# A change to a kernel

A Trainium2 kernel in raw Bass. Each change is traced through the code before it is run; then its result is given, and at the end why.

## The inputs

From the reference program:

~~~python
kernel_name = 'mk_seq_postln_d1_jaxref_r8_c4c50a'
~~~

The reference program's inputs, by name, type and shape:

~~~text
L0_attn_x: float32 [2, 1024, 256]
L0_attn_w_aq: float32 [4, 4, 256, 128]
L0_attn_w_ak: float32 [4, 256, 128]
L0_attn_w_av: float32 [4, 256, 128]
L0_attn_w_ao: float32 [4, 4, 128, 256]
L0_ffn_gate_w: float32 [256, 64]
L0_ffn_bias: float32 [64]
L0_ffn_w_gate: float32 [64, 256, 96]
L0_ffn_w_up: float32 [64, 256, 96]
L0_ffn_w_down: float32 [64, 96, 256]
L0_ffn_ws_gate: float32 [256, 96]
L0_ffn_ws_up: float32 [256, 96]
L0_ffn_ws_down: float32 [96, 256]
~~~

## The kernel

This version passes the check below. Parts that the changes do not touch are left out, as marked.

~~~python
from contextlib import ExitStack
import numpy as np
import concourse.bass as bass
from concourse import mybir
ALU = mybir.AluOpType
ACT = mybir.ActivationFunctionType
AX_X = mybir.AxisListType.X
F32 = mybir.dt.float32
F32R = mybir.dt.float32r
BF16 = mybir.dt.bfloat16
U32 = mybir.dt.uint32
P = 128
B, T, M = 2, 1024, 256
G, H, D = 4, 4, 128
NT = T // P
TILES = B * NT
MC = M // P
HD = H * D
NEG = -1e30
EPS = 1e-5
E, K, F = 64, 6, 96
EG, KG = 8, 4
# ... lines 23 to 25 left out
HOMES = 28
# ... lines 27 to 32 left out
HALF = P // 2
# ... lines 34 to 37 left out
W_AT, T_AT, ROW = M, M + E, M + E + 4
FAR = 1.0e5
ABOVE, GONE = 1e30, -3e38
SLOTS = E * HALF
UNITS = TILES * G
HEADS = UNITS * H
PTB = 3
# ... lines 45 to 76 stand in the diff
    (("rtr",), -1, (9, 9, 9, 9)),
    (("shared",), -1, (9, 9, 9, 9)),
    (("pick", 0), -1, (11, 10, 10, 10)),
    (("ht",), -1, (11, 11, 11, 11)),
    (("pick", 1), -1, (11, 12, 11, 12)),
    (("sd",), -1, (12, 12, 12, 12)),
    (("pick", 2), -1, (12, 12, 12, 12)),
    (("pick", 3), -1, (12, 13, 13, 13)),
# ... lines 85 to 91 stand in the diff
        u, j = waiting.pop(0)
        seq.append(("pv", u, j))
        if j == blocks(u) - 1:
            seq.append(("omul", u))
    def lagging(n):
        u, h = divmod(n, H)
        for j in range(-(-h * blocks(u) // H), -(-(h + 1) * blocks(u) // H)):
            seq.append(("ptrans", u, j))
            waiting.append((u, j))
            if len(waiting) > LAG:
                product()
            yield j
    def drain(below):
        while waiting and waiting[0][0] < below:
            product()
    def misc(i, at):
        out = []
        for step, ahead, heads in BETWEEN:
# ... lines 110 to 143 stand in the diff
    p = TILES - 1
    seq += [("pick", p - 1, 6), ("pick", p - 1, 7), ("count", p - 1), ("place", p - 1)]
    for m in range(HEADS - late, HEADS):
        for _ in lagging(m):
            pass
    drain(UNITS)
# ... lines 150 to 169 stand in the diff
assert [s[1:] for s in SEQ if s[0] == "qkt"] == list(ROPE_AT)
def build(nc, x, w_aq, w_ak, w_av, w_ao, gate_w, bias, w_gate, w_up, w_down, ws_gate, ws_up, ws_down,
# ... lines 172 to 177 stand in the diff
    with ExitStack() as ctx:
        def sb(name, shape, dt, where=ctx):
            return where.enter_context(nc.sbuf_tensor(name, shape, dt))
        def sem(name):
            return ctx.enter_context(nc.semaphore(name))
        ident = sb("ident", [P, P], F32)
# ... lines 184 to 194 left out
        bias_sb = sb("bias_sb", [P, E], F32)
        blank = sb("blank", [P, ROW], F32)
        token = sb("token", [P, 1], F32)
        taken = sb("taken", [P, E], BF16)
        wr_hi = sb("wr_hi", [P, MC, 256], F32R)
        wr_lo = sb("wr_lo", [P, MC, 256], F32R)
# ... lines 201 to 257 stand in the diff
        exp = ExitStack()
        wexp = sb("wexp", [P, HOMES, 2 * 2 * MC * F + 2 * M], F32, exp)
        srow = sb("srow", [P, PAIRS, ROW], F32, exp)
        sxt = sb("sxt", [P, 2, MC, P], F32, exp)
        gsig = sb("gsig", [P, 2, F], F32, exp)
        gact = sb("gact", [P, 2, F], F32, exp)
# ... lines 264 to 278 left out
        s_ps = ctx.enter_context(nc.psum_tensor("s_ps", [P, 2, T], F32))
        o_ps = ctx.enter_context(nc.psum_tensor("o_ps", [P, 512], F32))
        ring = ctx.enter_context(nc.psum_tensor("ring", [P, RING, 512], F32))
# ... lines 282 to 285 left out
        wo_loaded = sem("wo_loaded")
# ... lines 287 to 291 left out
        wlo_ready = [sem(f"wlo_ready{n}") for n in range(6)]
        wmisc_hi_ready = sem("wmisc_hi_ready")
        wmisc_lo_ready = sem("wmisc_lo_ready")
        picked = sem("picked")
        hid_e_ready = sem("hid_e_ready")
        htr_ready = sem("htr_ready")
        blank_stored = sem("blank_stored")
# ... lines 299 to 311 stand in the diff
        ptrans_ready = sem("ptrans_ready")
        pv_done = sem("pv_done")
        inv_ready = sem("inv_ready")
# ... lines 315 to 317 left out
        attn_ready = sem("attn_ready")
        var_ready = sem("var_ready")
# ... lines 320 to 335 left out
        experts_loaded = [sem(f"experts_loaded{n}") for n in range(HOMES)]
# ... lines 337 to 360 left out
        def scores_used(n):
            few = blocks(n // H) <= 4 and (n < 2 or blocks((n - 2) // H) <= 4)
            return n - 3 if few else n - 1
        GATE_UP = 2 * 2 * MC * F
        def gate_up_weights(n, e, c):
            return wexp[:, n % HOMES, 0:GATE_UP].rearrange("p (e a c f) -> p e a c f", e=2, a=2, c=MC)[:, e, :, c, :]
        def down_weights(n, e):
# ... lines 368 to 380 stand in the diff
            eng.wait_ge(ring_read[r], turn + 1)
# ... lines 382 to 388 stand in the diff
            if n > 0:
                eng.wait_ge(semaphore, n)
        def x_bank(n):
            return s_ps[:, 0, n % 2 * 512:n % 2 * 512 + MC * P]
        def gate_bank(n):
            return s_ps[:, 1, n % 2 * 512:n % 2 * 512 + 2 * F]
# ... lines 395 to 398 left out
        def sum_rows(c):
            if c % 2 == 1:
                return fsum[:, c, 0, :]
            return (ring[:, 0, :], ring[:, 1, :], ring[:, 2, :], o_ps[:, :])[c // 2]
        table_rows = sums.rearrange("(a r) m -> r a m", a=TABLES)
        token_rows = [sums[a * TABLE:a * TABLE + TOKENS, :].rearrange("(p c r) m -> p c (r m)", p=P, c=FINAL)
                      for a in range(TABLES)]
# ... lines 406 to 413 stand in the diff
                src = {"K": w_ak, "V": w_av}.get(name)
                src = w_aq[name] if src is None else src
                sp.dma_start(w_raw[:, n, :].rearrange("p (h y) -> p h y", h=H),
                             src.rearrange("h (p c) d -> p h (c d)", c=MC)).then_inc(w_loaded[n], 16)
                if n == 0:
                    sp.dma_start(cos_sb[:, :, :], rope_cos.rearrange("(n p) d -> p n d", p=P)
                                 ).then_inc(table_loaded, 16)
                    sp.dma_start(sin_sb[:, :, :], rope_sin.rearrange("(n p) d -> p n d", p=P)
                                 ).then_inc(table_loaded, 16)
            sp.dma_start(raw_r[:, :, 0:E], gate_w.rearrange("(p c) e -> p c e", c=MC)).then_inc(wr_loaded, 16)
            sp.dma_start(raw_r[:, :, E:E + F], ws_gate.rearrange("(p c) e -> p c e", c=MC)).then_inc(wr_loaded, 16)
            sp.dma_start(raw_r[:, :, E + F:], ws_up.rearrange("(p c) e -> p c e", c=MC)).then_inc(wr_loaded, 16)
            sp.dma_start(raw_d, ws_down).then_inc(wsd_loaded, 16)
# ... lines 427 to 437 stand in the diff
                    dst = wexp[:, k, 0:GATE_UP].rearrange("p (e a y) -> p e a y", e=2, a=2)[:, :, a, :]
                    sp.dma_start(dst, w[2 * n:2 * n + 2, :, :].rearrange("e (p c) f -> p e (c f)", c=MC)
                                 ).then_inc(experts_loaded[k], 16)
                sp.dma_start(wexp[0:F, k, GATE_UP:].rearrange("f (e m) -> f e m", e=2),
# ... lines 442 to 452 stand in the diff
                             ).then_inc(experts_blank, 16)
            bytes_of_home = (GATE_UP + 2 * M) * 4
            sp.dma_start(table_rows[TOKENS:, :, :],
# ... lines 456 to 468 stand in the diff
                    sp.wait_ge(inv_ready, u + 1)
                    used(sp, inv_loaded[u % 2], 16 * (u // 2))
                    for a in range(P // 32):
                        sp.dma_start(inverses[u % 2, :].rearrange("(h a q) -> a h q", h=H, q=32)[a, :, :],
                                     inv_t[32 * a:32 * a + H, u % 2, :]).then_inc(inv_stored, 16)
                    sp.wait_ge(inv_stored, 64 * (u + 1))
                    used(sp, o_ready, u - 1)
# ... lines 476 to 500 stand in the diff
                load_pair(n)
            for n in range(TURNS):
                sp.wait_ge(erow_sent[n], 16 * (PAIRS // TURNS))
            for c in range(FINAL):
                for a in range(TABLES):
                    sp.dma_start(fsum[:, c, a, :], token_rows[a][:, c, :]).then_inc(fsum_loaded[c], 16)
            for c in range(FINAL):
                sp.wait_ge(fout_ready, PER_ROW * (c + 1))
                sp.dma_start(out_rows[:, c, :], fout[:, c, :]).then_inc(out_stored, 16)
            sp.wait_ge(out_stored, 16 * FINAL)
        @block.gpsimd
        def _(pool):
            own = [0]
            def link(ins):
                own[0] += 1
                ins.then_inc(pool_own, 1)
                pool.wait_ge(pool_own, own[0])
# ... lines 518 to 522 left out
            pool.memset(blank[:, T_AT:T_AT + 1], FAR).then_inc(const_ready, 1)
# ... lines 524 to 542 left out
            link(pool.iota(spare[:, :], pattern=[[0, 1]], base=TOKENS, channel_multiplier=1,
                           allow_small_or_imprecise_dtypes=True))
            pool.iota(token[:, :], pattern=[[0, 1]], base=-P, channel_multiplier=1,
                      allow_small_or_imprecise_dtypes=True).then_inc(const_ready, 1)
            for s in SEQ:
# ... lines 548 to 564 stand in the diff
                if s[0] == "place":
                    i = s[1]
                    if i == 0:
                        pool.wait_ge(blank_stored, 16)
                    pool.wait_ge(placed, i + 1)
                    for k in range(K):
# ... lines 571 to 574 left out
            pool.wait_ge(experts_blank, 16 * (TILES + 1))
            pool.wait_ge(z_stored, 16 * TILES)
# ... lines 577 to 585 left out
            for c in range(FINAL):
                pool.wait_ge(fvar_ready, c + 1)
                pool.tensor_tensor(frs[:, c, :], fve[:, c, :], minus_half[:, :].to_broadcast([P, PER_ROW]), ALU.pow
                                   ).then_inc(frs_ready, 1)
        @block.scalar
# ... lines 591 to 596 stand in the diff
                    act.wait_ge(w_loaded[n], 16)
                    split(w_hi_f[:, n, :], w_raw[:, n, :]).then_inc(whi_ready[n], 1)
                if s == MISC_AT:
                    act.wait_ge(wr_loaded, 48)
                    split(wr_hi[:, :, :], raw_r).then_inc(wmisc_hi_ready, 1)
                    act.wait_ge(wsd_loaded, 16)
                    split(wsd_hi[:, :], raw_d).then_inc(wmisc_hi_ready, 1)
# ... lines 604 to 645 stand in the diff
                    act.activation(probs[:, u % 2, h, 0:blocks(u) * P], s_ps[:, n % 2, score_cols(n)], ACT.Exp,
                                   bias=neg_max[:, n % 8:n % 8 + 1],
                                   accum_out=row_sum[:, u % 2, h:h + 1]).then_inc(probs_ready, 1)
                if kind == "ptrans":
                    n = PT_AT[s[1:]]
                    act.wait_ge(ptrans_ready, n + 1)
                    if n >= PTB:
                        act.wait_ge(pv_done, n - PTB + 1)
# ... lines 654 to 660 left out
                if kind == "rtr":
# ... lines 662 to 664 left out
                    act.activation(sig[:, :], bank(s)[:, 0:E + F], ACT.Exp, scale=-1.0).then_inc(exp_ready, 1)
                if kind == "ht":
# ... lines 667 to 669 left out
                    split(ht_hi[:, :], bank(s)[0:F, 0:P]).then_inc(ht_hi_ready, 1)
            act.wait_ge(attention_left, 1)
            act.activation(act_cell[:, :], minus_half[:, :], ACT.Sigmoid)
            act.wait_ge(z_stored, 16 * TILES)
            for n in range(2):
                act.wait_ge(scattered[n], 8 * K * TILES)
# ... lines 676 to 681 left out
            def slots_in(n):
                act.wait_ge(st_ready, n + 1)
                used(act, gu_ready, n - 1)
                act.activation(sxt[:, n % 2, :, :], x_bank(n).rearrange("p (c s) -> p c s", c=MC),
                               ACT.Copy).then_inc(sxt_ready, 1)
            def gate_sig(n):
                act.wait_ge(gu_ready, n + 1)
                used(act, hid_e_ready, n - 1)
                act.activation(gsig[:, n % 2, :], gate_bank(n)[:, 0:F], ACT.Sigmoid).then_inc(gsig_ready, 1)
# ... lines 691 to 708 left out
            for c in range(FINAL):
                act.wait_ge(nmr_ready, c + 1)
                for r in range(PER_ROW):
                    cols = slice(r * M, (r + 1) * M)
                    act.activation(fout[:, c, cols], sum_rows(c)[:, cols], ACT.Identity, bias=nmr[:, c, r:r + 1],
                                   scale=frs[:, c, r:r + 1]).then_inc(fout_ready, 1)
        @block.tensor
        def _(pe):
            def begin(step):
# ... lines 718 to 729 stand in the diff
                    pe.wait_ge(x_loaded[i % XB], 16 * (i // XB + 1))
                    xc = x_sb[:, i % XB, :].rearrange("t (p c) -> t c p", c=MC)
                    for c in range(MC):
                        ins = pe.transpose(bank(s)[:, c * P:(c + 1) * P], xc[:, c, :], ident[:, :])
                    ins.then_inc(xt_ready, 1)
                if kind == "proj":
                    i, name = s[1:]
                    n = BLOCKS.index(name)
                    read(pe, ("xt", i))
# ... lines 739 to 764 stand in the diff
                        last = e == width
                        for qp, kp in PASSES:
                            pe.matmul(s_ps[:, n % 2, c + a:c + e], q[qp], k[kp][:, a:e],
                                      start=(qp == kp == 0), stop=(qp == 1 and not last))
                        if last:
                            ins = pe.matmul(s_ps[:, n % 2, c + e - P:c + e], ident_bf[:, :], causal_bf[:, :],
                                            start=False, stop=True)
                    ins.then_inc(scores_ready, 1)
                if kind == "ptrans":
# ... lines 774 to 778 left out
                    ins.then_inc(ptrans_ready, 1)
                if kind == "pv":
                    u, j = s[1:]
                    (i, g), n = divmod(u, G), PT_AT[s[1:]]
                    read(pe, ("ptrans", u, j))
                    if g == 0 and j == blocks(u) - 1:
# ... lines 785 to 791 stand in the diff
                    pe.wait_ge(wo_loaded, 16)
                    for h in range(G * H):
                        if h % H == 0:
                            pe.wait_ge(o_ready, G * i + h // H + 1)
                        ins = pe.matmul(bank(s)[:, 0:M], ot[:, h // H, (h % H) * P:(h % H + 1) * P], wo[:, h, :],
                                        start=(h == 0), stop=(h == G * H - 1))
                    ins.then_inc(attn_ready, 1)
# ... lines 799 to 805 left out
                if kind == "rtr":
                    read(pe, ("x1t", s[1]))
                    pe.wait_ge(wmisc_lo_ready, 2)
# ... lines 809 to 814 left out
                if kind == "ht":
                    read(pe, ("rtr", s[1]))
                    pe.transpose(bank(s)[0:F, 0:P], hid[:, :], ident[:, :]).then_inc(ht_ready, 1)
# ... lines 818 to 837 left out
            def gate_up(n):
                pe.wait_ge(experts_loaded[n % HOMES], 48 * (n // HOMES + 1))
# ... lines 840 to 847 left out
            def hidden_t(n):
                pe.wait_ge(hid_e_ready, n + 1)
                used(pe, hid_t_ready, n - 1)
                pe.transpose(hidden_bank(n), hid_e[:, n % 2, :], ident[:, :]).then_inc(htr_ready, 1)
# ... lines 852 to 878 left out
        def _(dve):
            def low(lo, raw, hi):
                return dve.tensor_tensor(lo, raw, hi.bitcast(F32), ALU.subtract)
# ... lines 882 to 893 left out
            for s in SEQ:
                for name in LOW_AT.get(s, []):
                    n = BLOCKS.index(name)
                    dve.wait_ge(whi_ready[n], 1)
                    low(w_lo_f[:, n, :], w_raw[:, n, :], w_hi_f[:, n, :]).then_inc(wlo_ready[n], 1)
                if s == MISC_AT:
                    dve.wait_ge(wmisc_hi_ready, 2)
                    low(wr_lo[:, :, :], raw_r, wr_hi[:, :, :]).then_inc(wmisc_lo_ready, 1)
                    low(wsd_lo[:, :], raw_d, wsd_hi[:, :]).then_inc(wmisc_lo_ready, 1)
                    dve.wait_ge(wmisc_lo_ready, 2)
# ... lines 904 to 933 stand in the diff
                    dve.wait_ge(scores_ready, n + 1)
                    dve.tensor_reduce(neg_max[:, n % 8:n % 8 + 1], s_ps[:, n % 2, score_cols(n)], AX_X, ALU.max,
                                      negate=True).then_inc(max_ready, 1)
                if kind == "ptrans" and s[2] == 0:
# ... lines 938 to 941 left out
                    dve.transpose(inv_t[:, u % 2, :], inv_sum[:, u % 2, :]).then_inc(inv_ready, 1)
                if kind == "omul":
# ... lines 944 to 946 left out
                    dve.wait_ge(pv_done, PT_AT[(u, blocks(u) - 1)] + 1)
                    if i >= 1:
                        dve.wait_ge(attn_ready, i)
                    dve.tensor_tensor(ot[:, g, :], o_ps[:, :], inv_row[:, u % 2, :], ALU.mult).then_inc(o_ready, 1)
# ... lines 951 to 957 stand in the diff
                    dve.tensor_scalar(var_eps[:, :], mean_var[:, 1:2], EPS, None, ALU.add).then_inc(var_ready, 1)
                if kind == "norm":
                    i = s[1]
                    dve.wait_ge(rstd_ready, i + 1)
                    if i >= 2:
                        dve.wait_ge(scattered[i % 2], 16 * K * (i // 2))
                    dve.tensor_scalar(row[:, i % 2, 0:M], y_sb[:, :], mean_var[:, 0:1], rstd[:, 0:1],
                                      ALU.subtract, ALU.mult).then_inc(x1_ready, 1)
# ... lines 966 to 977 left out
                if kind == "shared":
                    rtr = ("rtr", s[1])
# ... lines 980 to 1042 left out
            dve.wait_ge(placed, TILES)
            dve.tensor_copy(dve_cell[:, :], slot8[:, 0:1]).then_inc(attention_left, 1)
            links[0] = 0
            def step(ins):
# ... lines 1047 to 1077 left out
            def add(ins):
# ... lines 1079 to 1085 left out
            def spread(c):
# ... lines 1087 to 1092 left out
                dve.tensor_scalar(fve[:, c, :], fmv[:, c, :, 1], EPS, None, ALU.add).then_inc(fvar_ready, 1)
# ... lines 1094 to 1112 left out
def kernel(**inputs):
# ... lines 1114 to 1119 left out
    for name, a in [(n, np.ascontiguousarray(inputs[n])) for n in _INS] + [("rope_cos", cos), ("rope_sin", sin)]:
        arrays[f"in_{name}_dram"] = a
        args.append(nc.dram_tensor(f"in_{name}_dram", a.shape, _mybir.dt.from_np(a.dtype), kind="ExternalInput").ap())
    args.append(nc.dram_tensor("out_0_dram", (B, T, M), F32, kind="ExternalOutput").ap())
# ... lines 1124 to 1126 left out
~~~

## The check

Each version is built for the chip and then run in the instruction-level simulator with its race detector on. The run must end, and the outputs must be finite and agree with the reference within bounds. A version can fail by a data race, a semaphore race, a deadlock, NaN or inf, wrong values, a read of memory that it has not written, or a refusal by the build. The simulator fills memory that was never written with NaN and refuses most reads of bytes that still belong to an earlier tile.

## Change 1, to the kernel above

~~~diff
--- before.py
+++ after.py
@@ -45,32 +45,22 @@
 LAG = 2
 RING = 3
 XB = 3
-POOL_TILES = range(4, NT)
-BLOCKS = ["K", "V", 0, 1, 2, 3]
-HIGH_AT = {("xt", 0): ["K"], ("proj", 0, "K"): [0], ("proj", 0, 0): [1], ("qkt", 0, "K"): ["V", 2, 3]}
-LOW_AT = {("xt", 0): ["K"], ("proj", 0, "K"): [0], ("proj", 0, 0): [1], ("qkt", 0, "K"): ["V"], ("proj", 0, 1): [2],
-          ("score", 0, 0): [3]}
-MISC_AT = ("score", 0, 2)
+QB = 3
+ROPE_LAG = 2
+PRE_BANKS = 8
+BLOCKS = ["K", 0, 1, 2, 3, "V"]
+HIGH_AT = {("xt", 0): ["K"], ("proj", 0, "K"): [0], ("proj", 0, 0): [1], ("proj", 0, 1): [2, 3, "V"]}
+LOW_AT = {("xt", 0): ["K"], ("proj", 0, "K"): [0], ("proj", 0, 0): [1], ("proj", 0, 1): [2], ("proj", 0, 2): [3],
+          ("proj", 0, 3): ["V"]}
+MISC_AT = ("proj", 1, "V")
 BLOCKS_IN_TURN = [n for names in HIGH_AT.values() for n in names]
 def blocks(u):
     return u // G % NT + 1
 BETWEEN = [
-    (("qkt", 1), 0, (1, 0, 0, 0)),
-    (("proj", 2), 0, (2, 1, 1, 1)),
-    (("qkt", 2), 0, (6, 5, 4, 4)),
-    (("proj", 3), 0, (6, 6, 5, 5)),
-    (("qkt", 3), 0, (8, 8, 8, 8)),
-    (("xt",), 1, (6, 7, 7, 6)),
-    (("proj", "K"), 1, (10, 9, 9, 9)),
-    (("qkt", "K"), 1, (12, 11, 11, 11)),
-    (("proj", 0), 1, (12, 11, 12, 11)),
-    (("qkt", 0), 1, (13, 13, 14, 14)),
-    (("proj", 1), 1, (13, 13, 14, 14)),
-    (("proj", "V"), 1, (14, 12, 14, 14)),
     (("pick", 6), -2, (1, 1, 0, 0)),
     (("pick", 7), -2, (1, 1, 1, 1)),
     (("count",), -2, (2, 1, 2, 2)),
-    (("place",), -2, (3, 3, 3, 3)),
+    (("place",), -2, (4, 4, 4, 4)),
     (("outproj",), -1, (6, 7, 6, 6)),
     (("norm",), -1, (7, 7, 7, 7)),
     (("x1t",), -1, (8, 8, 8, 8)),
@@ -85,7 +75,20 @@
     (("pick", 4), -1, (14, 14, 14, 13)),
     (("pick", 5), -1, (14, 14, 15, 13)),
 ]
-AT_START = [("qkt", "K"), ("proj", 0), ("qkt", 0), ("proj", 1), ("proj", "V")]
+def projections():
+    seq, roped = [("xt", 0)], []
+    for i in range(TILES):
+        for name in BLOCKS:
+            seq.append(("proj", i, name))
+            if name != "V":
+                roped.append(("qkt", i, name))
+            if len(roped) > ROPE_LAG:
+                seq.append(roped.pop(0))
+            if name == 2 and i + 1 < TILES:
+                seq.append(("xt", i + 1))
+            if (i, name) == (TILES - 1, 1):
+                seq += [("qsplit", 0), ("qsplit", 1)]
+    return seq + roped
 def schedule():
     seq, waiting = [], []
     def product():
@@ -110,34 +113,24 @@
             tile = i + ahead
             if heads[min(i % NT, len(heads) - 1)] != at or not 0 <= tile < TILES:
                 continue
-            if not (ahead == 1 and tile % NT == 0 and step in AT_START):
-                out.append((step[0], tile) + step[1:])
+            out.append((step[0], tile) + step[1:])
         return out
     late = H + 1
     for n in range(HEADS):
         u, h = divmod(n, H)
         i, g = divmod(u, G)
-        if n % (NT * G * H) == 0:
-            if i == 0:
-                seq += [("xt", 0), ("proj", 0, "K"), ("proj", 0, 0), ("qkt", 0, "K"), ("proj", 0, 1), ("qkt", 0, 0),
-                        ("proj", 0, "V")]
-            if i:
-                seq += [("qkt", i, "K"), ("proj", i, 0)]
-                for m in range(n - late, n):
-                    for _ in lagging(m):
-                        pass
-                drain(u)
-                seq += [("qkt", i, 0), ("proj", i, 1), ("proj", i, "V")]
         seq.append(("score", u, h))
         before = n - late
         first = True
-        if before >= 0 and before // (NT * G * H) == n // (NT * G * H):
+        if before >= 0:
             for _ in lagging(before):
                 if first:
                     seq.append(("exp", u, h))
                 first = False
         if first:
             seq.append(("exp", u, h))
+        if h == 0 and 1 <= u < UNITS - 1:
+            seq.append(("qsplit", u + 1))
         if (g, h) == (1, 2):
             drain(i * G)
         seq += misc(i, n % (G * H))
@@ -150,20 +143,24 @@
     seq += [(s, p) for s in ("outproj", "norm", "x1t", "rtr")] + [("pick", p, n) for n in range(8)]
     seq += [(s, p) for s in ("count", "place", "shared", "ht", "sd")]
     return seq
-def by_pool(step):
-    return step[1] % NT in POOL_TILES
-RINGED = ("xt", "proj", "qkt", "ptrans", "outproj", "x1t", "rtr", "ht", "count", "sd")
+PRE_RINGED = ("xt", "proj", "qkt")
+RINGED = ("ptrans", "outproj", "x1t", "rtr", "ht", "count", "sd")
 def ring_places(seq):
-    places, n = {}, 0
+    places, m, n = {}, 0, 0
     for s in seq:
+        if s[0] in PRE_RINGED:
+            places[s] = (m % PRE_BANKS, m // PRE_BANKS)
+            m += 1
         if s[0] in RINGED:
-            places[s] = (n % RING, n // RING)
+            places[s] = (PRE_BANKS + n % RING, n // RING)
             n += 1
     return places
-SEQ = schedule()
+SEQ = projections() + schedule()
 PLACE = ring_places(SEQ)
+PRE_TURNS = [sum(r == n for r, _ in PLACE.values()) for n in range(PRE_BANKS)]
 PT_AT = {s[1:]: n for n, s in enumerate(s for s in SEQ if s[0] == "ptrans")}
 PT_ALL = len(PT_AT)
+PROJ_ALL = 6 * TILES
 PROJ_AT = {s[1:]: n for n, s in enumerate(s for s in SEQ if s[0] == "proj")}
 ROPE_AT = {k: n for n, k in enumerate(k for k in PROJ_AT if k[1] != "V")}
 QKT_AT = {s[1:]: n for n, s in enumerate(s for s in SEQ if s[0] == "qkt")}
@@ -172,6 +169,7 @@
           rope_cos, rope_sin, out):
     slot_rows = nc.dram_tensor("slot_rows", (E * HALF, ROW), F32, kind="Internal").ap()
     inverses = nc.dram_tensor("inverses", (2, P * H), F32, kind="Internal").ap()
+    q_rows = nc.dram_tensor("q_rows", (UNITS * P, HD), F32, kind="Internal").ap()
     sums = nc.dram_tensor("sums", (TABLES * TABLE, M), F32, kind="Internal").ap()
     xf = x.rearrange("b t m -> (b t) m")
     of = out.rearrange("b t m -> (b t) m")
@@ -201,57 +199,67 @@
         wsd_hi = sb("wsd_hi", [F, M], F32R)
         wsd_lo = sb("wsd_lo", [F, M], F32R)
         att = ExitStack()
-        w_hi = sb("w_hi", [P, 6, H, MC, D], F32R, att)
-        w_lo = sb("w_lo", [P, 6, H, MC, D], F32R, att)
-        kt = sb("kt", [P, G, 2, T], F32R, att)
+        kt = [sb("kt0", [P, G, 2, T], F32R, att)]
+        v_sb = [sb("v0", [P, G, NT, D], F32, att)]
+        raw = ExitStack()
+        w_raw = sb("w_raw", [P, 6, H * MC * D], F32, raw)
+        raw.close()
+        kt.append(sb("kt1", [P, G, 2, T], F32R, att))
+        v_sb.append(sb("v1", [P, G, NT, D], F32, att))
+        pre = ExitStack()
+        w_hi = sb("w_hi", [P, 6, H, MC, D], F32R, pre)
+        w_lo = sb("w_lo", [P, 6, H, MC, D], F32R, pre)
+        cos_sb = sb("cos_sb", [P, NT, D // 2], F32, pre)
+        sin_sb = sb("sin_sb", [P, NT, D // 2], F32, pre)
+        xt_hi = sb("xt_hi", [P, 2, MC, P], F32R, pre)
+        xt_lo = sb("xt_lo", [P, 2, MC, P], F32R, pre)
+        q_cos = sb("q_cos", [P, 2, H, 2, D // 2], F32, pre)
+        q_sin = sb("q_sin", [P, 2, H, 2, D // 2], F32, pre)
+        q_rot = sb("q_rot", [P, 2, H, 2, D // 2], F32, pre)
+        q_out = sb("q_out", [P, QB, HD], F32, pre)
+        pre.close()
+        probs = sb("probs", [P, 2, H, T], F32, att)
+        pt = sb("pt", [P, PTB, HD], F32, att)
+        ot = sb("ot", [P, G, HD], F32, att)
+        x1t_hi = sb("x1t_hi", [P, MC, P], F32R, att)
+        x1t_lo = sb("x1t_lo", [P, MC, P], F32R, att)
+        wo = sb("wo", [P, G * H, M], F32, att)
+        inv_row = sb("inv_row", [P, 2, HD], F32, att)
+        y_sb = sb("y_sb", [P, M], F32, att)
+        z_sb = sb("z_sb", [P, M], F32, att)
+        ht_hi = sb("ht_hi", [F, P], F32R, att)
+        ht_lo = sb("ht_lo", [F, P], F32R, att)
+        sig = sb("sig", [P, E + F], F32, att)
+        hid = sb("hid", [P, F], F32, att)
+        biased = sb("biased", [P, E], F32, att)
+        top2 = sb("top2", [P, EG, 8], F32, att)
+        left = sb("left", [P, E + 8 - K], F32, att)
+        chose = sb("chose", [P, E], BF16, att)
+        chose_s = sb("chose_s", [P, E], F32, att)
+        fits = sb("fits", [P, E], F32, att)
+        ahead = sb("ahead", [P, E], F32, att)
+        rest = sb("rest", [P, 96], F32, att)
+        q_raw = sb("q_raw", [P, QB, HD], F32, att)
         qt_hi = sb("qt_hi", [P, 2, HD], F32R, att)
         qt_lo = sb("qt_lo", [P, 2, HD], F32R, att)
-        probs = sb("probs", [P, 2, H, T], F32, att)
-        pt = sb("pt", [P, PTB, HD], F32, att)
-        v_sb = sb("v_sb", [P, NT, G * D], F32, att)
-        wo = sb("wo", [P, G * H, M], F32, att)
-        ot = sb("ot", [P, G, HD], F32, att)
-        cos_sb = sb("cos_sb", [P, NT, D // 2], F32, att)
-        sin_sb = sb("sin_sb", [P, NT, D // 2], F32, att)
         x_sb = sb("x_sb", [P, XB, M], F32, att)
-        xt_hi = sb("xt_hi", [P, MC, P], F32R, att)
-        xt_lo = sb("xt_lo", [P, MC, P], F32R, att)
-        q_cos = sb("q_cos", [P, H, 2, D // 2], F32, att)
-        q_sin = sb("q_sin", [P, H, 2, D // 2], F32, att)
-        q_rot = sb("q_rot", [P, H, 2, D // 2], F32, att)
+        row = sb("row", [P, 2, ROW], F32, att)
+        inv_sum = sb("inv_sum", [P, 2, 32], F32, att)
+        inv_t = sb("inv_t", [P, 2, 32], F32, att)
         neg_max = sb("neg_max", [P, 8], F32, att)
         row_sum = sb("row_sum", [P, 2, H], F32, att)
-        inv_sum = sb("inv_sum", [P, 2, 32], F32, att)
-        inv_row = sb("inv_row", [P, 2, HD], F32, att)
-        inv_t = sb("inv_t", [P, 2, 32], F32, att)
-        row = sb("row", [P, 2, ROW], F32, att)
-        y_sb = sb("y_sb", [P, M], F32, att)
         stats = sb("stats", [P, 6], F32, att)
         mean_var = sb("mean_var", [P, 2], F32, att)
         var_eps = sb("var_eps", [P, 1], F32, att)
         rstd = sb("rstd", [P, 1], F32, att)
-        x1t_hi = sb("x1t_hi", [P, MC, P], F32R, att)
-        x1t_lo = sb("x1t_lo", [P, MC, P], F32R, att)
-        sig = sb("sig", [P, E + F], F32, att)
-        hid = sb("hid", [P, F], F32, att)
-        ht_hi = sb("ht_hi", [F, P], F32R, att)
-        ht_lo = sb("ht_lo", [F, P], F32R, att)
-        z_sb = sb("z_sb", [P, M], F32, att)
-        biased = sb("biased", [P, E], F32, att)
-        top2 = sb("top2", [P, EG, 8], F32, att)
         group = sb("group", [P, EG + KG], F32, att)
         group_top = sb("group_top", [P, 8], F32, att)
         group_left = sb("group_left", [P, EG + KG], F32, att)
         barred = sb("barred", [P, EG], F32, att)
         open_ = sb("open_", [P, E + 8 - K], F32, att)
         top8 = sb("top8", [P, 8], F32, att)
-        left = sb("left", [P, E + 8 - K], F32, att)
-        chose = sb("chose", [P, E], BF16, att)
-        chose_s = sb("chose_s", [P, E], F32, att)
         top_sum = sb("top_sum", [P, 1], F32, att)
         top_inv = sb("top_inv", [P, 1], F32, att)
-        fits = sb("fits", [P, E], F32, att)
-        ahead = sb("ahead", [P, E], F32, att)
         slot8 = sb("slot8", [P, 8], F32, att)
         slot_u = sb("slot_u", [P, 2, 8], U32, att)
         att.close()
@@ -299,13 +307,17 @@
         experts_blank = sem("experts_blank")
         attention_left = sem("attention_left")
         x_loaded = [sem(f"x_loaded{n}") for n in range(XB)]
-        ring_read = [sem(f"ring_read{r}") for r in range(RING)]
+        ring_read = [sem(f"ring_read{r}") for r in range(PRE_BANKS + RING)]
         xt_ready = sem("xt_ready")
         xt_hi_ready = sem("xt_hi_ready")
         proj_ready = sem("proj_ready")
         rot_ready = sem("rot_ready")
         qkt_ready = sem("qkt_ready")
-        qk_hi_ready = sem("qk_hi_ready")
+        k_hi_ready = sem("k_hi_ready")
+        q_stored = [sem(f"q_stored{n}") for n in range(QB)]
+        q_loaded = [sem(f"q_loaded{n}") for n in range(QB)]
+        q_hi_ready = sem("q_hi_ready")
+        q_ready = sem("q_ready")
         scores_ready = sem("scores_ready")
         max_ready = sem("max_ready")
         probs_ready = sem("probs_ready")
@@ -368,13 +380,11 @@
             return wexp[0:F, n % HOMES, GATE_UP + e * M:GATE_UP + (e + 1) * M]
         def bytes_of(*tiles):
             return sum(int(np.prod(z.shape[1:])) * 4 for z in tiles)
-        w_raw = probs[:, :, :, :].rearrange("p s h t -> p (s h t)")[:, 0:6 * H * MC * D].rearrange(
-            "p (n x) -> p n x", n=6)
         w_hi_f = w_hi[:, :, :, :, :].rearrange("p n h c d -> p n (h c d)")
         w_lo_f = w_lo[:, :, :, :, :].rearrange("p n h c d -> p n (h c d)")
-        kt_hi, kt_lo = kt[:, :, 0, :], kt[:, :, 1, :]
-        raw_r = ot[:, 0, :].rearrange("p (c n) -> p c n", c=MC)
-        raw_d = ot[0:F, 1, 0:M]
+        kt_hi, kt_lo = [z[:, :, 0, :] for z in kt], [z[:, :, 1, :] for z in kt]
+        raw_r = q_raw[:, 0, :].rearrange("p (c n) -> p c n", c=MC)
+        raw_d = q_raw[0:F, 1, 0:M]
         PASSES = ((0, 0), (0, 1), (1, 0))
         def read(eng, step):
             r, turn = PLACE[step]
@@ -382,7 +392,10 @@
         def reader(ins, step):
             ins.then_inc(ring_read[PLACE[step][0]], 1)
         def bank(step):
-            return ring[:, PLACE[step][0], :]
+            r = PLACE[step][0]
+            if r < 4:
+                return s_ps[:, r // 2, r % 2 * 512:r % 2 * 512 + 512]
+            return o_ps[:, :] if r == 4 else ring[:, (r - 5) % RING, :]
         def wide(ap, n):
             return ap.rearrange("p (a x) -> p a x", a=1).to_broadcast([P, n, ap.shape[1]])
         def used(eng, semaphore, n):
@@ -406,8 +419,9 @@
         out_rows = of.rearrange("(p c r) m -> p c (r m)", p=P, c=FINAL)
         @block.sync
         def _(sp):
-            def load_x(i):
-                sp.dma_start(x_sb[:, i % XB, :], xf[i * P:(i + 1) * P, :]).then_inc(x_loaded[i % XB], 16)
+            def load_x(n):
+                i = n % TILES
+                sp.dma_start(x_sb[:, n % XB, :], xf[i * P:(i + 1) * P, :]).then_inc(x_loaded[n % XB], 16)
             load_x(0)
             for name in BLOCKS_IN_TURN:
                 n = BLOCKS.index(name)
@@ -427,11 +441,8 @@
             sp.dma_start(bias_sb[:, :], bias.rearrange("(a e) -> a e", a=1).to_broadcast([P, E])
                          ).then_inc(bias_loaded, 16)
             load_x(1)
-            sp.dma_start(wo[:, :, :], w_ao.rearrange("g h d m -> d (g h) m")).then_inc(wo_loaded, 16)
+            load_x(2)
             sp.wait_ge(const_ready, 1)
-            sp.dma_start(slot_rows.rearrange("(p n) r -> p n r", p=P),
-                         blank[:, :].rearrange("p (a r) -> p a r", a=1).to_broadcast([P, E * HALF // P, ROW])
-                         ).then_inc(blank_stored, 16)
             def load_pair(n):
                 k = n % HOMES
                 for a, w in enumerate((w_gate, w_up)):
@@ -442,11 +453,11 @@
                              w_down[2 * n:2 * n + 2, :, :].rearrange("e f m -> f e m")
                              ).then_inc(experts_loaded[k], 16)
             homes = [0]
-            def load_homes(*left):
-                there = min(bytes_of(*left) // bytes_of_home, HOMES)
+            def load_homes(*left, most=HOMES):
+                there = min(bytes_of(*left) // bytes_of_home, HOMES, homes[0] + most)
                 for n in range(homes[0], there):
                     load_pair(n)
-                homes[0] = there
+                homes[0] = max(homes[0], there)
             def blank_sums(i):
                 sp.dma_start(table_rows[i * P:(i + 1) * P, 1:, :],
                              blank[:, 0:M].rearrange("p (a r) -> p a r", a=1).to_broadcast([P, TABLES - 1, M])
@@ -456,13 +467,31 @@
                          blank[:, 0:M].rearrange("p (a r) -> p a r", a=1).to_broadcast([P, TABLES, M])
                          ).then_inc(experts_blank, 16)
             for s in SEQ:
-                if s[0] == "xt" and 1 <= s[1] < TILES - 1:
-                    i = s[1] + 1
-                    if i >= XB:
-                        sp.wait_ge(var_ready, i - XB + 1)
-                    load_x(i)
-                if s[0] == "proj" and s[2] == 3:
+                if s[0] == "xt" and s[1] >= 1:
+                    sp.wait_ge(xt_ready, s[1])
+                    load_x(s[1] + 2)
+                if s == ("proj", 2, "V"):
                     sp.wait_ge(proj_ready, PROJ_AT[s[1:]] + 1)
+                    sp.dma_start(slot_rows.rearrange("(p n) r -> p n r", p=P),
+                                 blank[:, :].rearrange("p (a r) -> p a r", a=1).to_broadcast([P, E * HALF // P, ROW])
+                                 ).then_inc(blank_stored, 16)
+                if s[0] == "qkt" and s[2] != "K":
+                    u = s[1] * G + s[2]
+                    read(sp, s)
+                    sp.dma_start(q_rows[u * P:(u + 1) * P, :], q_out[:, u % QB, :]).then_inc(q_stored[u % QB], 16)
+                if s == ("score", 0, 0):
+                    sp.wait_ge(proj_ready, PROJ_ALL)
+                    sp.wait_ge(rot_ready, len(ROPE_AT))
+                    sp.wait_ge(qkt_ready, len(QKT_AT))
+                    for n in range(QB):
+                        sp.wait_ge(q_stored[n], 16 * len(range(n, UNITS, QB)))
+                    sp.dma_start(wo[:, :, :], w_ao.rearrange("g h d m -> d (g h) m")).then_inc(wo_loaded, 16)
+                    sp.wait_ge(xt_ready, TILES)
+                    load_x(TILES + 2)
+                if s[0] == "x1t":
+                    sp.wait_ge(var_ready, s[1] + 1)
+                    if s[1] + XB < TILES:
+                        load_x(TILES + s[1] + XB)
                     blank_sums(s[1])
                 if s[0] == "ptrans" and s[2] == 0:
                     u = s[1]
@@ -476,25 +505,25 @@
                     sp.dma_start(inv_row[:, u % 2, :],
                                  inverses[u % 2:u % 2 + 1, :].to_broadcast([P, P * H])
                                  ).then_inc(inv_loaded[u % 2], 16)
-                if s == ("proj", TILES - 1, 3):
-                    sp.wait_ge(proj_ready, len(PROJ_AT))
-                    load_homes(w_hi, w_lo)
+                if s[0] == "omul" and 11 * G <= s[1] < UNITS - G:
+                    sp.wait_ge(pv_done, PT_ALL // B)
+                    load_homes(kt[0], v_sb[0], most=1)
                 for g in range(G):
                     if s == ("ptrans", UNITS - G + g, 0 if g else NT - 1):
                         sp.wait_ge(scores_ready, HEADS - H * (G - 1 - g))
-                        load_homes(w_hi, w_lo, *[kt[:, 0, :, :]] * (g + 1))
+                        load_homes(kt[0], v_sb[0], *[kt[1][:, 0, :, :]] * (g + 1))
                 if s == ("omul", UNITS - 2):
-                    sp.wait_ge(ptrans_ready, PT_AT[(UNITS - 2, blocks(UNITS - 2) - 1)] + 1)
-                    load_homes(w_hi, w_lo, kt, qt_hi, qt_lo, probs[:, 0, :, :])
+                    sp.wait_ge(pv_done, PT_AT[(UNITS - 2, blocks(UNITS - 2) - 1)] + 1)
+                    load_homes(kt[0], v_sb[0], kt[1], *[v_sb[1][:, 0, :, :]] * (G - 1))
                 if s == ("outproj", TILES - 1):
-                    sp.wait_ge(ptrans_ready, PT_ALL)
-                    load_homes(w_hi, w_lo, kt, qt_hi, qt_lo, probs)
                     sp.wait_ge(pv_done, PT_ALL)
-                    load_homes(w_hi, w_lo, kt, qt_hi, qt_lo, probs, pt, v_sb)
+                    load_homes(kt[0], v_sb[0], kt[1], v_sb[1], probs, pt)
                 if s[0] == "sd":
                     i = s[1]
                     read(sp, s)
                     sp.dma_start(sums[i * P:(i + 1) * P, :], z_sb[:, :]).then_inc(z_stored, 16)
+            sp.wait_ge(attn_ready, TILES)
+            load_homes(kt[0], v_sb[0], kt[1], v_sb[1], probs, pt, ot)
             sp.wait_ge(z_stored, 16 * TILES)
             for n in range(HOMES, PAIRS):
                 sp.wait_ge(dn_ready, SLOT_CUTS[2] + 4 * (n - HOMES))
@@ -548,17 +577,16 @@
                 if s[0] == "proj" and s[2] != "V":
                     n = ROPE_AT[s[1:]]
                     read(pool, s)
-                    if n >= 1:
-                        pool.wait_ge(qkt_ready, n)
-                    if by_pool(s):
-                        i = s[1] % NT
-                        raw = q_cos[:, :, :, :].rearrange("p h a d -> p (h a) d")
-                        link(pool.tensor_tensor(q_sin[:, :, :, :].rearrange("p h a d -> p (h a) d"), raw,
-                                                wide(sin_sb[:, i, :], 2 * H), ALU.mult))
-                        link(pool.tensor_tensor(raw, raw, wide(cos_sb[:, i, :], 2 * H), ALU.mult))
-                    pool.tensor_tensor(q_rot[:, :, 0, :], q_cos[:, :, 0, :], q_sin[:, :, 1, :], ALU.subtract)
-                    pool.tensor_tensor(q_rot[:, :, 1, :], q_cos[:, :, 1, :], q_sin[:, :, 0, :], ALU.add
+                    used(pool, qkt_ready, n - 1)
+                    rot, by_cos, by_sin = (z[:, n % 2, :, :, :] for z in (q_rot, q_cos, q_sin))
+                    pool.tensor_tensor(rot[:, :, 0, :], by_cos[:, :, 0, :], by_sin[:, :, 1, :], ALU.subtract)
+                    pool.tensor_tensor(rot[:, :, 1, :], by_cos[:, :, 1, :], by_sin[:, :, 0, :], ALU.add
                                        ).then_inc(rot_ready, 1)
+                if s[0] == "qsplit":
+                    u = s[1]
+                    pool.wait_ge(q_hi_ready, u + 1)
+                    pool.tensor_tensor(qt_lo[:, u % 2, :], q_raw[:, u % QB, :], qt_hi[:, u % 2, :].bitcast(F32),
+                                       ALU.subtract).then_inc(q_ready, 1)
                 if s[0] == "outproj":
                     pool.wait_ge(var_ready, s[1] + 1)
                     pool.tensor_tensor(rstd[:, :], var_eps[:, :], minus_half[:, :], ALU.pow).then_inc(rstd_ready, 1)
@@ -591,6 +619,9 @@
         def _(act):
             def split(hi, raw):
                 return act.activation(hi, raw, ACT.Copy)
+            def load_q(u):
+                act.wait_ge(q_stored[u % QB], 16 * (u // QB + 1))
+                act.dma_start(q_raw[:, u % QB, :], q_rows[u * P:(u + 1) * P, :]).then_inc(q_loaded[u % QB], 16)
             for s in SEQ:
                 for name in HIGH_AT.get(s, []):
                     n = BLOCKS.index(name)
@@ -604,42 +635,45 @@
                 kind = s[0]
                 if kind == "xt":
                     act.wait_ge(xt_ready, s[1] + 1)
-                    if s[1] >= 1:
-                        act.wait_ge(proj_ready, 6 * s[1])
-                    split(xt_hi[:, :, :], bank(s)[:, 0:MC * P].rearrange("p (c t) -> p c t", c=MC)
+                    used(act, proj_ready, 6 * (s[1] - 1))
+                    split(xt_hi[:, s[1] % 2, :, :], bank(s)[:, 0:MC * P].rearrange("p (c t) -> p c t", c=MC)
                           ).then_inc(xt_hi_ready, 1)
                 if kind == "proj" and s[2] == "V":
                     act.wait_ge(proj_ready, PROJ_AT[s[1:]] + 1)
-                    if s[1] == NT:
-                        act.wait_ge(pv_done, PT_ALL // B)
-                    reader(act.activation(v_sb[:, s[1] % NT, :], bank(s), ACT.Copy), s)
-                if kind == "proj" and s[2] != "V" and by_pool(s):
-                    n = ROPE_AT[s[1:]]
-                    act.wait_ge(proj_ready, PROJ_AT[s[1:]] + 1)
-                    if n >= 1:
-                        act.wait_ge(rot_ready, n)
-                    reader(act.activation(q_cos[:, :, :, :].rearrange("p h a d -> p (h a d)"), bank(s), ACT.Copy), s)
+                    b, j = divmod(s[1], NT)
+                    reader(act.activation(v_sb[b][:, :, j, :], bank(s).rearrange("p (g d) -> p g d", g=G), ACT.Copy), s)
                 if kind == "qkt":
                     i, name = s[1:]
                     act.wait_ge(qkt_ready, QKT_AT[s[1:]] + 1)
                     if name == "K":
                         if i == NT:
-                            act.wait_ge(scores_ready, HEADS // B)
+                            for n in range(6):
+                                act.wait_ge(wlo_ready[n], 1)
                         c = i % NT * P
-                        dst, src = kt_hi[:, :, c:c + P], bank(s).rearrange("p (g t) -> p g t", g=G)
+                        split(kt_hi[i // NT][:, :, c:c + P], bank(s).rearrange("p (g t) -> p g t", g=G)
+                              ).then_inc(k_hi_ready, 1)
                     else:
                         u = i * G + name
-                        dst, src = qt_hi[:, u % 2, :], bank(s)
-                        if u >= 2:
-                            act.wait_ge(scores_ready, H * (u - 1))
-                    split(dst, src).then_inc(qk_hi_ready, 1)
+                        used(act, q_stored[u % QB], 16 * (u // QB))
+                        reader(act.activation(q_out[:, u % QB, :], bank(s), ACT.Copy), s)
+                if s == ("xt", NT):
+                    act.wait_ge(wmisc_lo_ready, 2)
+                    for u in range(QB):
+                        load_q(u)
+                if kind == "qsplit":
+                    u = s[1]
+                    act.wait_ge(q_loaded[u % QB], 16 * (u // QB + 1))
+                    used(act, scores_ready, H * (u - 1))
+                    split(qt_hi[:, u % 2, :], q_raw[:, u % QB, :]).then_inc(q_hi_ready, 1)
+                    if 1 <= u < UNITS - 2:
+                        act.wait_ge(q_ready, u)
+                        load_q(u + 2)
                 if kind == "exp":
                     u, h = s[1:]
                     n = u * H + h
                     act.wait_ge(max_ready, n + 1)
                     if u < 2:
-                        for m in range(6):
-                            act.wait_ge(wlo_ready[m], 1)
+                        act.wait_ge(proj_ready, PROJ_ALL)
                     else:
                         act.wait_ge(ptrans_ready, PT_AT[(u - 2, blocks(u - 2) - 1)] + 1)
                         act.wait_ge(inv_ready, u - 1)
@@ -718,12 +752,14 @@
                 r, turn = PLACE[step]
                 if turn >= 1:
                     pe.wait_ge(ring_read[r], turn)
+                elif r >= PRE_BANKS:
+                    pe.wait_ge(ring_read[r - RING], PRE_TURNS[r - RING])
             pe.wait_ge(ident_ready, 1)
             for s in SEQ:
                 kind = s[0]
                 if s == ("score", 0, 0):
                     pe.wait_ge(const_ready, 2)
-                if kind in RINGED:
+                if kind in PRE_RINGED + RINGED:
                     begin(s)
                 if kind == "xt":
                     i = s[1]
@@ -739,26 +775,30 @@
                     pe.wait_ge(wlo_ready[n], 1)
                     for c in range(MC):
                         for xp, wp in PASSES:
-                            ins = pe.matmul(bank(s), (xt_hi, xt_lo)[xp][:, c, :], (w_hi, w_lo)[wp][:, n, :, c, :],
+                            ins = pe.matmul(bank(s), (xt_hi, xt_lo)[xp][:, i % 2, c, :], (w_hi, w_lo)[wp][:, n, :, c, :],
                                             start=(c == 0 and xp == wp == 0), stop=(c == MC - 1 and xp == 1))
                     ins.then_inc(proj_ready, 1)
                 if kind == "qkt":
+                    n = QKT_AT[s[1:]] % 2
                     pe.wait_ge(rot_ready, QKT_AT[s[1:]] + 1)
                     for h in range(H):
                         ins = pe.transpose(bank(s)[:, h * P:(h + 1) * P],
-                                           q_rot[:, h, :, :].rearrange("p a d -> p (a d)"), ident[:, :])
+                                           q_rot[:, n, h, :, :].rearrange("p a d -> p (a d)"), ident[:, :])
                     ins.then_inc(qkt_ready, 1)
                 if kind == "score":
                     u, h = s[1:]
                     (i, g), n = divmod(u, G), u * H + h
-                    read(pe, ("qkt", i, g))
                     if h == 0:
+                        pe.wait_ge(q_ready, u + 1)
                         read(pe, ("qkt", i, "K"))
+                    if n < 4:
+                        r = n % 2 * 2 + n // 2
+                        pe.wait_ge(ring_read[r], PRE_TURNS[r])
                     heads_done = scores_used(n)
                     if heads_done > 0:
                         pe.wait_ge(probs_ready, heads_done)
                     q = [z[:, u % 2, h * P:(h + 1) * P] for z in (qt_hi, qt_lo)]
-                    k = [z[:, g, :] for z in (kt_hi, kt_lo)]
+                    k = [z[i // NT][:, g, :] for z in (kt_hi, kt_lo)]
                     width, c = blocks(u) * P, score_cols(n).start
                     for a in range(0, width, 512):
                         e = min(a + 512, width)
@@ -785,7 +825,9 @@
                         read(pe, ("proj", i, "V"))
                     if j == 0 and u >= 1:
                         pe.wait_ge(o_ready, u)
-                    pe.matmul(o_ps[:, :], v_sb[:, j, g * D:(g + 1) * D], pt[:, n % PTB, :],
+                    if n == 0:
+                        pe.wait_ge(ring_read[4], PRE_TURNS[4])
+                    pe.matmul(o_ps[:, :], v_sb[i // NT][:, g, j, :], pt[:, n % PTB, :],
                               start=(j == 0), stop=(j == blocks(u) - 1)).then_inc(pv_done, 1)
                 if kind == "outproj":
                     i = s[1]
@@ -904,30 +946,25 @@
                 kind = s[0]
                 if kind == "xt":
                     dve.wait_ge(xt_hi_ready, s[1] + 1)
-                    reader(low(xt_lo[:, :, :], bank(s)[:, 0:MC * P].rearrange("p (c t) -> p c t", c=MC),
-                               xt_hi[:, :, :]), s)
-                if kind == "proj" and s[2] != "V" and not by_pool(s):
+                    reader(low(xt_lo[:, s[1] % 2, :, :], bank(s)[:, 0:MC * P].rearrange("p (c t) -> p c t", c=MC),
+                               xt_hi[:, s[1] % 2, :, :]), s)
+                if kind == "proj" and s[2] != "V":
                     i, n = s[1], ROPE_AT[s[1:]]
                     dve.wait_ge(proj_ready, PROJ_AT[s[1:]] + 1)
-                    if n >= 1:
-                        dve.wait_ge(rot_ready, n)
+                    used(dve, rot_ready, n - 1)
                     if n == 0:
                         dve.wait_ge(table_loaded, 32)
                     src = bank(s).rearrange("p (x d) -> p x d", d=D // 2)
-                    dve.tensor_tensor(q_cos[:, :, :, :].rearrange("p h a d -> p (h a) d"), src,
+                    dve.tensor_tensor(q_cos[:, n % 2, :, :, :].rearrange("p h a d -> p (h a) d"), src,
                                       wide(cos_sb[:, i % NT, :], 2 * H), ALU.mult)
-                    reader(dve.tensor_tensor(q_sin[:, :, :, :].rearrange("p h a d -> p (h a) d"), src,
+                    reader(dve.tensor_tensor(q_sin[:, n % 2, :, :, :].rearrange("p h a d -> p (h a) d"), src,
                                              wide(sin_sb[:, i % NT, :], 2 * H), ALU.mult), s)
-                if kind == "qkt":
-                    i, name = s[1:]
-                    dve.wait_ge(qk_hi_ready, QKT_AT[s[1:]] + 1)
-                    if name == "K":
-                        kt_cols = slice(i % NT * P, (i % NT + 1) * P)
-                        reader(low(kt_lo[:, :, kt_cols], bank(s).rearrange("p (g t) -> p g t", g=G),
-                                   kt_hi[:, :, kt_cols]), s)
-                    else:
-                        u = i * G + name
-                        reader(low(qt_lo[:, u % 2, :], bank(s), qt_hi[:, u % 2, :]), s)
+                if kind == "qkt" and s[2] == "K":
+                    i = s[1]
+                    dve.wait_ge(k_hi_ready, i + 1)
+                    b, c = i // NT, i % NT * P
+                    reader(low(kt_lo[b][:, :, c:c + P], bank(s).rearrange("p (g t) -> p g t", g=G),
+                               kt_hi[b][:, :, c:c + P]), s)
                 if kind == "score":
                     u, h = s[1:]
                     n = u * H + h
@@ -951,7 +988,11 @@
                 if kind == "outproj":
                     i = s[1]
                     dve.wait_ge(attn_ready, i + 1)
-                    reader(dve.tensor_tensor(y_sb[:, :], bank(s)[:, 0:M], x_sb[:, i % XB, :], ALU.add), s)
+                    if i == 0:
+                        dve.wait_ge(wo_loaded, 16)
+                    n = TILES + i
+                    dve.wait_ge(x_loaded[n % XB], 16 * (n // XB + 1))
+                    reader(dve.tensor_tensor(y_sb[:, :], bank(s)[:, 0:M], x_sb[:, n % XB, :], ALU.add), s)
                     read(dve, s)
                     after(dve.bn_stats(stats[:, :], y_sb[:, :]))
                     after(dve.bn_aggr(mean_var[:, :], stats[:, :]))
~~~

### Trace

1. Hunks in order.
- Constants and tables: `QB = 3`, `ROPE_LAG = 2`, `PRE_BANKS = 8`, `BLOCKS` reordered, `HIGH_AT`/`LOW_AT`/`MISC_AT` rekeyed, projection steps leave `BETWEEN`, "place" moves from 3 to 4.
- `projections()` emits every xt/proj/qkt first; `schedule()` loses its batch-boundary block and gains "qsplit".
- `ring_places`: eight pre banks, then places 8 to 10.
- DRAM `q_rows`; SBUF stacks `raw` and `pre`; two `kt` and `v_sb`.
- Semaphores `k_hi_ready`, `q_stored`, `q_loaded`, `q_hi_ready`, `q_ready`; `ring_read` grows to 11.
- `bank`, the SP loads and stores and `load_homes`, the Pool rope and qsplit, ACT's `load_q`, the PE waits, and DVE's rope and outproj.

2. Space and overlay, bytes per partition. `kt0` 32768, `v0` 16384. `w_raw` is 24576 and lies wholly under `kt1` (32768). `v1` is 16384, so `pre` starts at 98304.
`pre`: 24576 + 24576 + 2048 + 2048 + 2048 + 2048 + 4096 + 4096 + 4096 + 6144 = 75776.
The later tiles up to `rest`: 32768 + 6144 + 8192 + 1024 + 1024 + 16384 + 4096 + 1024 + 1024 + 512 + 512 = 72704. The small ones are 640 + 384 + 256 + 256 + 264 + 128 + 256 + 256 + 256 + 384 = 3080. Total 75784.
Thus `q_raw` starts at least 8 bytes past the end of `pre`, and `raw_r`, `q_raw`, `qt_*` and `x_sb` are clear of it. The attention set ends near 195 KB, less than before, since the old one held `w_hi`, `w_lo` and `probs` side by side.

3. Are overlaid tiles written while `pre` is live?
- `probs` (offset 0 to 32 KiB) covers `w_hi` and part of `w_lo`. `exp` for `u < 2` has `act.wait_ge(proj_ready, PROJ_ALL)`, 96 = 6*16, and PE is the last reader.
- `pt` is written by ACT after that wait. `ot` and `x1t` come after pv work.
- `wo` covers cos, sin, xt, `q_cos` and `q_sin`; `inv_row` covers `q_rot`. SP first waits `proj_ready`, `rot_ready` 80 and `qkt_ready` 80.
- `y_sb`, `z_sb`, `sig` and the rest cover `q_out`, which SP's stores read. SP waits every `q_stored` before issuing `wo`, and DVE at outproj 0 has `dve.wait_ge(wo_loaded, 16)`. ACT's `sig` follows DVE's results.
That last wait carries the ordering to DVE.

4. Does `left`, now in the overlay, lose constants set at the start? Its initial memsets, if any, are in omitted lines. `open_`, `group`, `inv_sum` and `row`, the padded inputs, stay outside `pre`. Nothing printed shows a setup write to `left`; no fault is established.

5. `kt1` over `w_raw`. At `i == NT` ACT waits `wlo_ready[n]` for all six, so DVE has read `w_raw`; ACT's own reads precede those. DVE writes `kt_lo[1]` after `k_hi_ready`. `v1` begins past `w_raw`. Closed.

6. PSUM places. 16 + 96 + 80 = 192 pre steps, so 24 on each of 8 banks. `bank`: r 0–3 lie in `s_ps`, 4 is `o_ps`, 5–7 are ring 0–2; r 8, 9, 10 give `(r - 5) % 3` = 0, 1, 2. `begin` waits `ring_read[r - RING]` = 5, 6, 7 at 24 on the first turn. Each pre step has exactly one reader: xt on DVE, rope on DVE's second product, V on ACT, K on DVE, q on ACT.
Scores: n = 0, 1, 2, 3 give r = 0, 2, 1, 3, so all four `s_ps` banks are awaited by n = 3. `score_cols` is omitted, but `scores_used` (n - 3 when few) agrees with four half slots placed that way. `pv` n = 0 waits bank 4.

7. Rope pipeline. Two slots: DVE `used(dve, rot_ready, n - 1)`; at n = 2 it waits 1, the slot of n = 0. Pool waits `qkt_ready` n - 1 before reusing `q_rot`. PE reads `QKT_AT % 2`. The lag list pops first-in first-out and its two leftovers are appended, so the assert on `ROPE_AT` order holds. `xt_hi` has two slots and ACT waits `6 * (i - 1)`: for tile 2, six projections of tile 0.
Could PE stall with rope lagging? At the third rope projection, qkt 0 is emitted; its rot needs only earlier steps. No cycle.

8. Weight feed. PE at proj(0, 0) needs `wlo_ready[1]`, made at DVE's `("proj", 0, "K")`; proj(0, "V") needs index 5, made at `("proj", 0, 3)`, with its high half from ACT at `("proj", 0, 1)`. Each comes at an earlier step.

9. q round trip. ACT writes `q_out[u % 3]` after `q_stored` 16*(u//3); at u = 3 it needs 16. SP stores after `read(sp, s)`. ACT loads after `q_stored` 16*(u//3 + 1). The Trainium skill's DMA page says only the full completion count means the data has landed, and that a shared queue is no substitute; both ends wait the full count, one transfer per slot in flight.
First loads at xt 8 wait `wmisc_lo_ready` 2, so `raw_r` and `raw_d` are spent; `MISC_AT` lies in tile 1.
qsplit u = 1 waits `q_ready` 1, then loads u = 3 into slot 0, which Pool finished at qsplit 0. The middle trip u = 30 loads 32 into slot 2, last used by 29. The last load, at u = 61, brings 63.
`qt` slot u % 2: `scores_ready` H*(u - 1), at u = 2 four heads of unit 0. PE waits `q_ready` u + 1, which follows `q_hi_ready`. Pool's operands are all SBUF, legal by the memory rule. Pool producing F32R is new here; the Trainium skill does not say it is refused.

10. x loads. n = 0, 1, 2 at the start; xt i loads i + 2 after `xt_ready` i, up to 17; score 0 loads 18 after `xt_ready` 16. Outproj i reads n = 16 + i; x1t i loads 19 + i after `var_ready` i + 1, same slot. The last is i = 12, n = 31. Every wait count matches `16 * (n // XB + 1)`.

11. Batch seam, n = 128. The old drain is gone. Score 128 waits `probs_ready` 127 and reuses 126's slot. exp(32, 0) waits the ptrans of unit 30; its final ptrans follows exp in SEQ, but PE needs for it bank reads of earlier ptrans and the exps of unit 30, all at earlier steps, so ACT is not waiting on itself. K and V of batch 1 have their own tiles.

12. Expert homes, 5120 bytes each. `kt0` + `v0` = 49152 gives 9, after `pv_done` PT_ALL // 2. Adding 8192 per group gives 11, 12, 14, 16 behind `scores_ready` of the matching unit. Adding 12288 gives 18 after pv of unit 62, when groups 0–2 of `v1` are done. `v1`, `probs`, `pt` give 137216, so 26, after all pv. `ot` gives 145408, so 28, after `attn_ready` 16. Each home stays inside bytes already released.

13. Other removals. `blank_sums` moves to x1t, still 16 calls plus the tail one, matching 16*(TILES + 1). The blank table store keeps `const_ready` 1 and `blank_stored`. The final phase's bank waits are omitted, and no verdict rests on them.

14. No fault was found. The riskiest access is DVE's `y_sb` write over `q_out`, closed by `wo_loaded`, which SP issues only after all `q_stored` counts. Residual doubt rests on Pool writing F32R and on omitted lines. The forecast is a pass.

Verdict before the run: it passes the check (chance of passing: 80 in 100).

### Result

The version passed the check. It also gave the right result on a Trainium2 chip.

## Why change 1 passed

A near version read memory that it had not written, or went out of bounds:

~~~text
RuntimeError: Attempt to read data for sbuf tensor q_raw (id: 52) accessed memory that's potentially conflicting with
  - q_out (line 178, 
~~~

From that version to this one:

~~~diff
--- before.py
+++ after.py
@@ -230,4 +230,14 @@
         ht_hi = sb("ht_hi", [F, P], F32R, att)
         ht_lo = sb("ht_lo", [F, P], F32R, att)
+        sig = sb("sig", [P, E + F], F32, att)
+        hid = sb("hid", [P, F], F32, att)
+        biased = sb("biased", [P, E], F32, att)
+        top2 = sb("top2", [P, EG, 8], F32, att)
+        left = sb("left", [P, E + 8 - K], F32, att)
+        chose = sb("chose", [P, E], BF16, att)
+        chose_s = sb("chose_s", [P, E], F32, att)
+        fits = sb("fits", [P, E], F32, att)
+        ahead = sb("ahead", [P, E], F32, att)
+        rest = sb("rest", [P, 96], F32, att)
         q_raw = sb("q_raw", [P, QB, HD], F32, att)
         qt_hi = sb("qt_hi", [P, 2, HD], F32R, att)
@@ -243,8 +253,4 @@
         var_eps = sb("var_eps", [P, 1], F32, att)
         rstd = sb("rstd", [P, 1], F32, att)
-        sig = sb("sig", [P, E + F], F32, att)
-        hid = sb("hid", [P, F], F32, att)
-        biased = sb("biased", [P, E], F32, att)
-        top2 = sb("top2", [P, EG, 8], F32, att)
         group = sb("group", [P, EG + KG], F32, att)
         group_top = sb("group_top", [P, 8], F32, att)
@@ -253,11 +259,6 @@
         open_ = sb("open_", [P, E + 8 - K], F32, att)
         top8 = sb("top8", [P, 8], F32, att)
-        left = sb("left", [P, E + 8 - K], F32, att)
-        chose = sb("chose", [P, E], BF16, att)
-        chose_s = sb("chose_s", [P, E], F32, att)
         top_sum = sb("top_sum", [P, 1], F32, att)
         top_inv = sb("top_inv", [P, 1], F32, att)
-        fits = sb("fits", [P, E], F32, att)
-        ahead = sb("ahead", [P, E], F32, att)
         slot8 = sb("slot8", [P, 8], F32, att)
         slot_u = sb("slot_u", [P, 2, 8], U32, att)
~~~

The tightest place is the start of `q_raw`. Its slots 0 and 1 hold `raw_r` and `raw_d` early, while `q_out`, the last tile of the closed `pre` stack, is still in use. `pre` takes 75776 bytes. The later tiles over the same bytes take 72704 up to `ht_lo`, and the ten from `sig` to `rest` add 3080. So `q_raw` starts at least 8 bytes past `q_out`. The padding line `rest = sb("rest", [P, 96], F32, att)` completes that.

The near version declared `q_raw` directly after `ht_lo`, at 72704, inside `q_out` (69632 to 75776). That is 3072 shared bytes: all of `raw_r` and all of `raw_d`. ACT writes `q_out` slots 1 and 2 at the `qkt` steps of tile 0, before `MISC_AT` is reached. The message names exactly `q_raw` against `q_out`; the refused read is likely ACT's split of `raw_r`. The rule is the check's: the simulator refuses most reads of bytes that another tile has taken.

The tiles that do overlay `q_out` are written after every `q_stored` count: SP waits them before issuing `wo`, and `dve.wait_ge(wo_loaded, 16)` carries that to DVE.

The trace in hindsight. The forecast was right. Step 2 decided it: recounted, 75776 against 72704 + 3080 = 75784 leaves at least 8 bytes clear, where the near version fell 3072 short. Step 3 closed the other half, the writes over `q_out`. The result settles two open doubts: Pool writing `qt_lo` as F32R is accepted, and `left` in the overlay loses nothing that matters. Steps 4, 6 and 13 rested partly on left-out lines: the initial memsets, `score_cols`, and the bank waits of the final phase.

To carry over. When a closed allocation stack is overlaid by later tiles, add up both sides in bytes and check that every tile used during the first phase starts past the closed stack's end, unless waits keep its use apart from that of the old tiles on its bytes. For each tile that does overlap, find the wait that carries the old tile's last read to the new writer.
